# A change to a kernel

A Trainium2 kernel in raw Bass. Each change is traced through the code before it is run; then its result is given, and at the end why.

## The inputs

From the reference program:

~~~python
kernel_name = 'mk_cond_resid_d4_seqx_r8_6dbbe5'
~~~

The reference program's inputs, by name, type and shape:

~~~text
x: float32 [32, 32, 256]
cond_2048: float32 [32, 256]
L0_cond_coupling: float32 [256, 256]
L0_cond_bias: float32 [256]
L1_cond_W_ih: float32 [256, 768]
L1_cond_W_hh: float32 [256, 768]
L1_cond_b_ih: float32 [768]
L1_cond_b_hh: float32 [768]
L3_cond_rms_weight: float32 [256]
L3_cond_Wk: float32 [256, 256]
L3_cond_Wo: float32 [256, 256]
L3_cond_ln_gamma: float32 [256]
L3_cond_ln_beta: float32 [256]
~~~

## The kernel

This version passes the check below. Parts that the changes do not touch are left out, as marked.

~~~python
from contextlib import ExitStack
import numpy as np
import concourse.bass as bass
from concourse import mybir
F32 = mybir.dt.float32
BF16 = mybir.dt.bfloat16
F16 = mybir.dt.float16
I32 = mybir.dt.int32
ALU = mybir.AluOpType
ACT = mybir.ActivationFunctionType
AX_X = mybir.AxisListType.X
P = 128
B, T, N = 32, 32, 256
R = N // P
J = 4
W = R * B
TILES = B // 4
FIRST = 3
HALFWAY = 14
PEEL = 3
NBLK = 8
EPS = 1e-6
DT, EPSN, ALPHA, BETA, CLAMP = 0.01, 0.08, 0.7, 0.8, 20.0
C = 0.5 * DT
SHIFT = ALPHA / BETA
# ... lines 26 to 38 left out
PU = 2 * PNC[4]
K_ID, K_FEAT, K_IND, K_BD, K_HALF, K_END = 0, 128, 130, 162, 178, 182
def constants():
    k = np.zeros((P, K_END), np.float32)
    k[:, K_ID:K_ID + P] = np.eye(P)
    p = np.arange(P)
    for r in range(R):
        k[:, K_FEAT + r] = -(P * r + p)
    k[p, K_IND + (p // T) * NBLK + (p % T) // (T // NBLK)] = 1
    k[p, K_BD + p // NBLK] = 1
    k[:, K_HALF:K_HALF + 4] = -0.5
    bsel = np.zeros((P, P), np.float32)
    for part in range(3):
        for j in range(J):
            for s in range(2):
                bsel[32 * part + 2 * j + s, 32 * j:32 * j + 32] = 1
    return k, bsel
def build(nc, x, cond, coupling, l0_bias, w_ih, w_hh, b_ih, b_hh, rms_w, wk, wo, gamma, beta, konst, kbsel, out):
    with ExitStack() as ctx:
        def sb(name, shape, dt=F32):
            return ctx.enter_context(nc.sbuf_tensor(name, shape, dt))
        def ps(name, shape, dt=F32):
            return ctx.enter_context(nc.psum_tensor(name, shape, dt))
        def sem(name):
            return ctx.enter_context(nc.semaphore(name))
        kon = sb("kon", [P, K_END])
        bselw = sb("bselw", [P, P])
        bselb = sb("bselb", [P, P], BF16)
        coup = sb("coup", [P, R, N])
        cmax = sb("cmax", [P, 3])
        unit = sb("unit", [P, 4])
        w_hi = sb("w_hi", [P, R, R, P], F16)
        w_lo = sb("w_lo", [P, R, R, P], F16)
        condn = sb("condn", [B + 1, N])
        condT = sb("condT", [P, W])
        xfirst = sb("xfirst", [B, FIRST, N])
        xn = sb("xn", [P, TILES, N])
        xT = sb("xT", [P, T, W])
        drv = sb("drv", [P, T, W])
        drv3 = sb("drv3", [P, T, W])
        lb = sb("lb", [P, R])
# ... lines 80 to 99 left out
        lin4 = sb("lin4", [P, 2, W])
        linf = sb("linf", [P, 3, W])
        q1f = sb("q1f", [P, W])
        wih = sb("wih", [P, R, 3, N])
        whh = sb("whh", [P, R, 3, N])
        bsrc = sb("bsrc", [P, 4, 64])
        bres = sb("bres", [8, N])
        bprt = sb("bprt", [8, N], BF16)
        bmov = sb("bmov", [P, N], BF16)
# ... lines 109 to 122 left out
        ixb = sb("ixb", [P, B * N])
        dist = sb("dist", [P, R, N])
        hat = sb("hat", [P, B * R * N])
        wkn = sb("wkn", [P, 2, N])
        won = sb("won", [P, 2, N])
        wkT = sb("wkT", [P, 2, N])
        woT = sb("woT", [P, 2, N])
        rmsb = sb("rmsb", [P, N])
        qvb = sb("qvb", [P, N])
        qk = sb("qk", [P, N])
        gam = sb("gam", [P, N])
        bet = sb("bet", [P, N])
        x3 = xn
        x3b = drv[:, :, :].rearrange("p t w -> p (t w)").rearrange("p (g n) -> p g n", g=TILES)
        blk = sb("blk", [P, 2, N])
        blkT = sb("blkT", [P, 2, 2, P])
# ... lines 139 to 157 left out
        p_l0 = ps("p_l0", [P, 512])
        p_gru = [ps(f"p_gru{i}", [P, 512]) for i in range(2)]
        p_x = ps("p_x", [P, 512])
        p_x3 = ps("p_x3", [P, 4, 2, N])
        scratch = nc.dram_tensor("grid_scratch", [B, N], F32, kind="Internal").ap()
        ident = kon[:, K_ID:K_ID + P]
        coupT = (p_gru[0], p_x)
        ld_coup, ld_cond, ld_kon = sem("ld_coup"), sem("ld_cond"), sem("ld_kon")
        ld_grid, ld_ih, ld_hh, ld_bias, ld_att, ld_kb = sem("ld_grid"), sem("ld_ih"), sem("ld_hh"), sem("ld_bias"), sem("ld_att"), sem("ld_kb")
        ld_x = [sem(f"ld_x{i}") for i in range(2)]
        ld_first, ld_ix = sem("ld_first"), sem("ld_ix")
        zeroed, grid_step, grid_ready, grid_out = sem("zeroed"), sem("grid_step"), sem("grid_ready"), sem("grid_out")
        cmax_ready, cmax_psum, unit_ready, unit_step = (
            sem("cmax_ready"), sem("cmax_psum"), sem("unit_ready"), sem("unit_step"))
        coupT_psum, w_hi_ready, w_hi_act, w_ready, condT_psum, start_ready = (
            sem("coupT_psum"), sem("w_hi_ready"), sem("w_hi_act"), sem("w_ready"), sem("condT_psum"), sem("start_ready"))
        xT_psum, first_psum, first_ready, xT_ready, dbias_ready, drv_ready = (
            sem("xT_psum"), sem("first_psum"), sem("first_ready"), sem("xT_ready"), sem("dbias_ready"), sem("drv_ready"))
        part_ready, rest_ready, bias_ready, bias_act, qk_ready = sem("part_ready"), sem("rest_ready"), sem("bias_ready"), sem("bias_act"), sem("qk_ready")
        q_ready, q_kept, clipped, t_hi_ready, t_ready, t_lo_ready = (
            sem("q_ready"), sem("q_kept"), sem("clipped"), sem("t_hi_ready"), sem("t_ready"), sem("t_lo_ready"))
# ... lines 179 to 185 left out
        rn_ready, pre_ready, un_ready, hB_ready, hT_ready = (
            sem("rn_ready"), sem("pre_ready"), sem("un_ready"), sem("hB_ready"), sem("hT_ready"))
        dist_ready, hat_ready, mix_ready = sem("dist_ready"), sem("hat_ready"), sem("mix_ready")
        wT_psum, wT_ready = sem("wT_psum"), sem("wT_ready")
        x3_psum, x3_act, x3_dve, x3b_ready = sem("x3_psum"), sem("x3_act"), sem("x3_dve"), sem("x3b_ready")
        blk_psum, blk_ready, blkT_psum, blkT_ready = sem("blk_psum"), sem("blk_ready"), sem("blkT_psum"), sem("blkT_ready")
        key_psum, val_psum, val_ready, ss_ready, sc_ready, ms_ready, rs_ready, score_ready = (
# ... lines 193 to 198 left out
        LIN = ["pa", "l3", "pb", "l4a", "lfb", "l4b", "pc", "lfc", "pd"]
        def lin_count(t, name):
            return len(LIN) * t + LIN.index(name) + 1
        q_of = {1: q1, 2: q2, 3: q3, 4: q4h}
        q_psum = p_x[:, 0:W]
        CUBIC = {1: -C / 3, 2: -C / 3, 3: -C / 3, 4: -2 * C / 9}
        SELF = {1: 1.0, 2: 0.0, 3: 0.0, 4: 2 * LFC[4]}
        SOFT = 7
# ... lines 207 to 211 left out
        block = ctx.enter_context(nc.Block())
        @block.sync
        def _(sp):
            sp.dma_start(coup[:, :, :], coupling.rearrange("(r p) n -> p r n", r=R)).then_inc(ld_coup, 16)
            sp.dma_start(condn[0:B, :], cond).then_inc(ld_cond, 16)
            sp.dma_start(condn[B:B + 1, :], l0_bias.rearrange("(o n) -> o n", o=1)).then_inc(ld_cond, 16)
            sp.dma_start(xfirst[:, :, :], x[:, 0:FIRST, :]).then_inc(ld_first, 16)
            rows = x.rearrange("(g b) t n -> (b t) g n", b=4)
            for h in range(2):
                sp.dma_start(xn[:, 4 * h:4 * h + 4, :], rows[:, 4 * h:4 * h + 4, :]).then_inc(ld_x[h], 16)
            sp.wait_ge(zeroed, 1)
            bi = b_ih.rearrange("(g r j i) -> j g r i", g=3, r=R, j=J)
            bh = b_hh.rearrange("(g r j i) -> j (g r) i", g=3, r=R, j=J)
            bd = bsrc[:, :, :].rearrange("p g (r i) -> p g r i", r=R)
            sp.dma_start(bd[0:8:2, 0, :, :], bi[:, 2, :, :]).then_inc(ld_bias, 16)
            sp.dma_start(bd[0:8:2, 1:3, :, :], bi[:, 0:2, :, :]).then_inc(ld_bias, 16)
            sp.dma_start(bd[1:8:2, 1:4, :, :].rearrange("p g r i -> p (g r) i"), bh).then_inc(ld_bias, 16)
            sp.dma_start(bselw[:, :], kbsel).then_inc(ld_kb, 16)
            rows = w_ih.rearrange("(r p) m -> p r m", r=R)
            sp.dma_start(wih[:, :, 0, :], rows[:, :, 2 * N:3 * N]).then_inc(ld_ih, 16)
            sp.dma_start(wih[:, :, 1:3, :].rearrange("p r g n -> p r (g n)"), rows[:, :, 0:2 * N]).then_inc(ld_ih, 16)
            sp.dma_start(whh[:, :, :, :].rearrange("p r g n -> p r (g n)"),
                         w_hh.rearrange("(r p) m -> p r m", r=R)).then_inc(ld_hh, 16)
            sp.wait_ge(grid_ready, 1)
            sp.dma_start(scratch.rearrange("b (q f) -> (b q) f", f=64), gridx[:, :]).then_inc(grid_out, 16)
            sp.wait_ge(grid_out, 16)
            flat = scratch.rearrange("b n -> (b n)")
            for h in range(4):
                seg = B * N // 4
                sp.dma_start(ixb[:, seg * h:seg * (h + 1)],
                             flat[seg * h:seg * (h + 1)].partition_broadcast(P)).then_inc(ld_ix, 16)
            sp.dma_start(wkn[:, :, :], wk.rearrange("(c p) h -> p c h", p=P)).then_inc(ld_att, 16)
            sp.dma_start(won[:, :, :], wo.rearrange("(c p) h -> p c h", p=P)).then_inc(ld_att, 16)
            sp.dma_start(rmsb[:, :], rms_w.partition_broadcast(P)).then_inc(ld_att, 16)
            sp.dma_start(gam[:, :], gamma.partition_broadcast(P)).then_inc(ld_att, 16)
            sp.dma_start(bet[:, :], beta.partition_broadcast(P)).then_inc(ld_att, 16)
            sp.dma_start(qvb[:, :], cond[1, :].partition_broadcast(P)).then_inc(ld_att, 16)
            for g in (0, 1, 4, 5):
                if g < 2:
                    sp.wait_ge(y_pool, g + 1)
                else:
                    sp.wait_ge(y_dve, g + 1)
                sp.dma_start(out[4 * g:4 * g + 4, :, :].rearrange("b t n -> (b t) n"), yout[:, g, :]).then_inc(stored, 16)
            sp.wait_ge(stored, 16 * TILES)
        @block.scalar
        def _(act):
            act.dma_start(kon[:, :], konst).then_inc(ld_kon, 16)
            act.dma_start(gridn[:, :], cond.rearrange("b (q f) -> (b q) f", f=64)).then_inc(ld_grid, 16)
            act.wait_ge(condT_psum, 1)
            cp = p_l0[:, 0:R * (B + 1)].rearrange("p (r b) -> p r b", r=R)
            nc.scalar.copy(condT[:, :].rearrange("p (r b) -> p r b", r=R), cp[:, :, 0:B])
            nc.scalar.copy(lb[:, :].rearrange("p (r o) -> p r o", o=1), cp[:, :, B:B + 1]).then_inc(start_ready, 1)
            def x_bank(k):
                h, r = divmod(k, R)
                act.wait_ge(xT_psum, k + 1)
                nc.scalar.copy(xT[:, FIRST:T, 32 * r + 16 * h:32 * r + 16 * h + 16].rearrange("p t b -> p b t"),
                               p_x3[:, k, :, :].rearrange("p g n -> p (g n)").rearrange(
                                   "p (b t) -> p b t", t=T)[:, :, FIRST:T]).then_inc(xT_ready, 1)
            def scale_p(t, which):
                act.wait_ge(p_ready, t + 1)
                if which == "f":
                    nc.scalar.mul(gpf[:, :], pu[:, :], -PU * LFC[0]).then_inc(spf_ready, 1)
                elif which == 2:
                    nc.scalar.mul(gp[:, 0, :], pu[:, :], PU * C).then_inc(sp2_ready, 1)
                else:
                    nc.scalar.mul(gp[:, 1, :], pu[:, :], -PU * L3C[0]).then_inc(sp3_ready, 1)
                    nc.scalar.mul(gp[:, 2, :], pu[:, :], -PU * L4C[0]).then_inc(sp4_ready, 1)
# ... lines 279 to 281 left out
            def hat_weight(b, r):
                act.wait_ge(dist_ready, b * R + (r + 1))
                nc.scalar.activation(hat[:, bass.ds(b * R * N + r * N, N)], dist[:, r, :], ACT.Relu,
                                     bias=1.0, scale=-1.0).then_inc(hat_ready, 1)
            def bias_part(n):
                if n == 0:
                    act.wait_ge(zeroed, 3)
                    act.wait_ge(ld_bias, 48)
                    nc.scalar.copy(bmov[0:8, :], bsrc[0:8, :, :].rearrange("p g f -> p (g f)")).then_inc(part_ready, 1)
                else:
                    act.wait_ge(rest_ready, 1)
                    nc.scalar.copy(bprt[:, :], bres[:, :]).then_inc(part_ready, 1)
                    nc.scalar.copy(bmov[32:40, :], bres[:, :]).then_inc(bias_act, 1)
# ... lines 295 to 307 left out
            def step(t, network, gates, hats):
                u_parity[0] = t % 2
                for s in range(1, 5):
                    if network:
# ... lines 312 to 316 left out
                        if s == 1:
                            act.wait_ge(clipped, t + 1)
                            src = q1[:, :]
                        nc.scalar.activation(sq[:, :], src, ACT.Square, scale=scale).then_inc(sq_ready, 1)
                    if t == 0:
                        x_bank(s - 1)
                    if s == 1:
                        if gates:
                            gate_rz(t - 2)
# ... lines 326 to 348 left out
                        if network and t != T - 1:
                            scale_p(t + 1, 2)
                            scale_p(t + 1, 34)
            act.wait_ge(first_psum, 1)
            nc.scalar.copy(xT[:, 0:FIRST, :].rearrange("p t w -> p (t w)"), p_x3[:, 3, 0, 0:FIRST * W]).then_inc(first_ready, 1)
            scale_p(0, 2)
            scale_p(0, 34)
            act.wait_ge(coupT_psum, 1)
            act.wait_ge(unit_step, 4)
            nc.scalar.activation(w_hi[:, 1, :, :].rearrange("p b n -> p (b n)"), coupT[1][:, 0:N], ACT.Copy,
                                 scale=unit[:, 1:2]).then_inc(w_hi_act, 1)
            for t in range(PEEL):
                step(t, True, t >= 2, False)
# ... lines 362 to 375 left out
            hat_weight(T - 2, 0)
            hat_weight(T - 2, 1)
            hat_batch(T - 1)
            act.wait_ge(wT_psum, 1)
            nc.scalar.copy(wkT[:, :, :].rearrange("p c n -> p (c n)"), p_x[:, :]).then_inc(wT_ready, 1)
            act.wait_ge(wT_psum, 2)
            nc.scalar.copy(woT[:, :, :].rearrange("p c n -> p (c n)"), p_l0[:, :]).then_inc(wT_ready, 1)
            def sampled(g):
                act.wait_ge(x3_psum, g + 1)
                nc.scalar.copy(x3[:, g, :], p_x3[:, g % 4, g // 4, :]).then_inc(x3_act, 1)
# ... lines 386 to 402 left out
            def block_sums(h):
                act.wait_ge(blk_psum, h + 1)
                nc.scalar.copy(blk[:, h, :], p_x[:, 0:N]).then_inc(blk_ready, 1)
# ... lines 406 to 421 left out
                act.dma_start(out[4 * g:4 * g + 4, :, :].rearrange("b t n -> (b t) n"), yout[:, g, :]).then_inc(stored, 16)
        @block.tensor
        def _(pe):
            pe.wait_ge(ld_coup, 16)
            pe.wait_ge(ld_kon, 16)
            for rm in range(R):
                for rnn in range(R):
                    ins = nc.tensor.transpose(coupT[rm][:, rnn * P:rnn * P + P], coup[:, rnn, P * rm:P * rm + P], ident)
            ins.then_inc(coupT_psum, 1)
            pe.wait_ge(ld_cond, 32)
            for r in range(R):
                ins = nc.tensor.transpose(p_l0[:, (B + 1) * r:(B + 1) * (r + 1)], condn[:, P * r:P * r + P], kon[0:B + 1, K_ID:K_ID + B + 1])
            ins.then_inc(condT_psum, 1)
            pe.wait_ge(cmax_ready, 1)
            nc.tensor.matmul(p_gru[1][:, 0:P], cmax[:, 0:1].broadcast_to([P, P]), ident, start=True, stop=True).then_inc(cmax_psum, 1)
            pe.wait_ge(ld_first, 16)
            for r in range(R):
                for t in range(FIRST):
                    c0 = (R * t + r) * B
                    ins = nc.tensor.transpose(p_x3[:, 3, 0, c0:c0 + B], xfirst[:, t, P * r:P * r + P], kon[0:B, K_ID:K_ID + B])
            ins.then_inc(first_psum, 1)
            def x_bank(k):
                h, r = divmod(k, R)
                pe.wait_ge(ld_x[h], 16)
                if k == 3:
                    pe.wait_ge(first_ready, 1)
                for g in range(4):
                    ins = nc.tensor.transpose(p_x3[:, k, g // 2, P * (g % 2):P * (g % 2) + P],
                                              xn[:, 4 * h + g, P * r:P * r + P], ident)
                ins.then_inc(xT_psum, 1)
            x_bank(0)
            def couple(w, tt, first, last):
                for rnn in range(R):
                    for rm in range(R):
                        ins = nc.tensor.matmul(p_l0[:, 32 * rnn:32 * rnn + 32], w[:, rm, rnn, :], tt[:, 32 * rm:32 * rm + 32],
                                               start=first and rnn == 0 and rm == 0, stop=last and rm == R - 1,
                                               skip_group_check=True)
                return ins
            def gate_bias(par):
                nc.tensor.matmul(p_gru[par][:, 0:N], bselb[:, :], bmov[:, :], start=True, stop=False, skip_group_check=True)
            def gate_x(par, r):
                for j in range(J):
                    nc.tensor.matmul(p_gru[par][32 * j:32 * j + 32, 0:192], x1[:, par, 32 * r:32 * r + 32],
                                     wih[:, r, :, :].rearrange("p g (q i) -> p g q i", q=R)[:, :, :, 32 * j:32 * j + 32], start=False, stop=False, skip_group_check=True)
            def gate_h(par, r):
                for j in range(J):
                    ins = nc.tensor.matmul(p_gru[par][32 * j:32 * j + 32, 64:256], hT[:, 32 * r:32 * r + 32],
                                           whh[:, r, :, :].rearrange("p g (q i) -> p g q i", q=R)[:, :, :, 32 * j:32 * j + 32], start=False, stop=(r == R - 1),
                                           skip_group_check=True)
                if r == R - 1:
                    ins.then_inc(gate_psum, 1)
# ... lines 473 to 475 left out
            def step(t, network, products):
                par = (t - 1) % 2
                for s in range(1, 5):
                    if network:
                        pe.wait_ge(t_hi_ready, t * 4 + s)
                        if s > 1:
                            pe.wait_ge(q_kept, t * 3 + s - 1)
                        if t == 0 and s == 1:
                            pe.wait_ge(w_hi_ready, 1)
                            pe.wait_ge(w_hi_act, 1)
                        couple(w_hi, t_hi, True, False)
                        if t == 0 and s == 1:
                            pe.wait_ge(w_ready, 1)
                        couple(w_lo, t_hi, False, False)
                    if network:
                        pe.wait_ge(t_lo_ready, t * 4 + s)
                        couple(w_hi, t_lo, False, True).then_inc(coupled, 1)
                        if t == 0 and s < 4:
                            x_bank(s)
                    if s == 1 and products:
                        if t == 1:
                            pe.wait_ge(bias_ready, 1)
                            pe.wait_ge(bias_act, 2)
                        gate_bias(par)
                    if products:
                        if s == 1:
                            if t == 1:
                                pe.wait_ge(ld_ih, 16 * 2)
                            pe.wait_ge(x1_ready, t)
                            gate_x(par, 0)
                        if s == 2:
                            gate_x(par, 1)
                        if s == 3:
                            if t == 1:
                                pe.wait_ge(ld_hh, 16)
                            pe.wait_ge(hT_ready, t)
                            gate_h(par, 0)
                        if s == 4:
                            gate_h(par, 1)
            for t in range(T):
                step(t, True, t >= 1)
            step(T, False, True)
            pe.wait_ge(ld_att, 16 * 6)
            pe.wait_ge(q_ready, 4 * T + 1)
            for n, (src, dst) in enumerate(((wkn, p_x), (won, p_l0))):
                for ch in range(2):
                    for ck in range(2):
                        c0 = ch * N + ck * P
                        ins = nc.tensor.transpose(dst[:, c0:c0 + P], src[:, ck, P * ch:P * ch + P], ident)
                ins.then_inc(wT_psum, 1)
            def sample(g):
                pe.wait_ge(mix_ready, 4 * g + 4)
                if g >= 4:
# ... lines 529 to 534 left out
                                               start=(r == 0 and g < 4), stop=(r == R - 1), skip_group_check=True)
                ins.then_inc(x3_psum, 1)
            def block_sums(h):
                pe.wait_ge(wT_ready, 2)
                if h == 1:
                    pe.wait_ge(blk_ready, 1)
                for g in range(4 * h, 4 * h + 4):
# ... lines 542 to 595 left out
            attend(1)
        @block.gpsimd
        def _(pool):
            nc.gpsimd.memset(bsrc[:, :, :], 0.0).then_inc(zeroed, 1)
            nc.gpsimd.memset(bmov[:, :], 0.0).then_inc(zeroed, 1)
            nc.gpsimd.memset(score[:, :, :], 0.0).then_inc(zeroed, 1)
            pool.wait_ge(ld_grid, 16)
            nc.gpsimd.tensor_scalar(gridn[:, :], gridn[:, :], 1.0, 0.5 * (N - 1), ALU.add, ALU.mult).then_inc(grid_step, 1)
            pool.wait_ge(grid_step, 1)
            nc.gpsimd.tensor_scalar(gridx[:, :], gridn[:, :], 0.0, float(N - 1), ALU.max, ALU.min).then_inc(grid_ready, 1)
            pool.wait_ge(start_ready, 1)
            nc.gpsimd.tensor_scalar(pu[:, :], condT[:, :], -SHIFT, 1.0 / PU, ALU.add, ALU.mult).then_inc(p_ready, 1)
            for n, c in enumerate((C, C / 3)):
                ins = nc.gpsimd.tensor_scalar(dbias[:, n, :], lb[:, :], -SHIFT, c, ALU.add, ALU.mult)
            ins.then_inc(dbias_ready, 1)
            pool.wait_ge(dbias_ready, 1)
            pool.wait_ge(first_ready, 1)
            driven = [0]
            def drive(first, last, third):
                c, dst = ((C, drv), (C / 3, drv3))[third]
                for r in range(R):
                    ins = nc.gpsimd.tensor_scalar(dst[:, first:last, 32 * r:32 * r + 32], xT[:, first:last, 32 * r:32 * r + 32],
                                                  c, dbias[:, third, r:r + 1], ALU.mult, ALU.add)
                ins.then_inc(drv_ready, 1)
                driven[0] += 1
                pool.wait_ge(drv_ready, driven[0])
            def bias_rest(source, part, out_ap, signal):
                pool.wait_ge(part_ready, part)
                nc.gpsimd.tensor_tensor(out_ap, source, (bmov[0:8, :], bprt[:, :])[part - 1], ALU.subtract).then_inc(signal, 1)
# ... lines 625 to 627 left out
            def step(t, network, inputs, gates, hats):
                if network:
                    pool.wait_ge(sp3_ready, t + 1)
                    nc.gpsimd.tensor_tensor(z[:, 1, :], drv[:, t, :], gp[:, 1, :], ALU.subtract).then_inc(z3_ready, 1)
                pool.wait_ge(clipped, t + 1)
                if inputs:
                    if not network:
                        pool.wait_ge(x2_ready, t - 2)
                    nc.gpsimd.tensor_tensor(x1[:, (t - 1) % 2, :], xT[:, t - 1, :], q1[:, :], ALU.add).then_inc(x1_ready, 1)
                if network:
                    pool.wait_ge(sp4_ready, t + 1)
                    nc.gpsimd.tensor_tensor(z[:, 2, :], drv[:, t, :], gp[:, 2, :], ALU.subtract).then_inc(z4_ready, 1)
                    nc.gpsimd.tensor_scalar(q1f[:, :], q1[:, :], LFC[1], 0.0, ALU.mult, ALU.add).then_inc(q1f_ready, 1)
                    if t == 0:
                        drive(0, FIRST, 1)
                    pool.wait_ge(spf_ready, t + 1)
                    nc.gpsimd.tensor_tensor(zf[:, :], drv3[:, t, :], gpf[:, :], ALU.subtract).then_inc(zf_ready, 1)
                    pool.wait_ge(q1f_ready, t + 1)
                    pool.wait_ge(zf_ready, t + 1)
                    nc.gpsimd.tensor_tensor(linf[:, 0, :], zf[:, :], q1f[:, :], ALU.add).then_inc(lfa_ready, 1)
                if t == 0:
                    bias_rest(bsrc[0:8, :, :].rearrange("p g f -> p (g f)"), 1, bres[:, :], rest_ready)
                    pool.wait_ge(rest_ready, 1)
                    bias_rest(bres[:, :], 2, bmov[64:72, :], bias_ready)
                    pool.wait_ge(bias_ready, 1)
                if gates:
                    keep(t)
                if t == 1:
                    pool.wait_ge(xT_ready, 2 * R)
                    drive(FIRST, T, 0)
                elif t in (2, 3):
                    drive((FIRST, HALFWAY)[t - 2], (HALFWAY, T)[t - 2], 1)
                if hats:
                    add_identity(nc.gpsimd, pool, t - PEEL - 1)
                if gates:
                    mix(t)
                if network:
                    pool.wait_ge(lin_done, lin_count(t, "pd"))
                    nc.gpsimd.tensor_scalar(pu[:, :], pn[:, 1, :], (-CLAMP - SHIFT) / PU, (CLAMP - SHIFT) / PU,
                                            ALU.max, ALU.min).then_inc(p_ready, 1)
                    if t != T - 1:
                        z2(t + 1)
# ... lines 670 to 706 left out
            def plus_shifted(m):
                for g in (2 * m, 2 * m + 1):
                    pool.wait_ge(gam_pool, g + 1)
                    nc.gpsimd.tensor_tensor(yout[:, g, :], nrm[:, g, :], x3b[:, g, :], ALU.add).then_inc(y_pool, 1)
# ... lines 711 to 724 left out
        def _(dve):
            dve.wait_ge(ld_coup, 16)
            nc.vector.tensor_reduce(cmax[:, 0:1], coup[:, :, :].rearrange("p r n -> p (r n)"), AX_X, ALU.max,
                                    apply_absolute_value=True).then_inc(cmax_ready, 1)
            dve.wait_ge(start_ready, 1)
            nc.vector.tensor_copy(q1raw[:, :], condT[:, :]).then_inc(q_ready, 1)
            nc.vector.tensor_copy(q1[:, :], condT[:, :]).then_inc(clipped, 1)
            nc.vector.tensor_copy(hT[:, :], condT[:, :]).then_inc(hT_ready, 1)
# ... lines 733 to 741 left out
            nc.vector.reciprocal(unit[:, 1:2], unit[:, 0:1]).then_inc(unit_step, 1)
            nc.vector.tensor_scalar(unit[:, 2:3], unit[:, 0:1], C, None, ALU.mult)
            nc.vector.tensor_scalar(unit[:, 3:4], unit[:, 0:1], C / 3, None, ALU.mult).then_inc(unit_ready, 1)
            dve.wait_ge(coupT_psum, 1)
            dve.wait_ge(unit_step, 4)
            for rm in range(R):
                hi = w_hi[:, rm, :, :].rearrange("p b n -> p (b n)")
                if rm == 0:
                    nc.vector.tensor_scalar(hi, coupT[0][:, 0:N], unit[:, 1:2], None, ALU.mult).then_inc(w_hi_ready, 1)
                    dve.wait_ge(w_hi_ready, 1)
                else:
                    dve.wait_ge(w_hi_act, 1)
                ins = nc.vector.scalar_tensor_tensor(out=w_lo[:, rm, :, :].rearrange("p b n -> p (b n)"), in0=coupT[rm][:, 0:N],
                                                     scalar=unit[:, 1:2], in1=hi, op0=ALU.mult, op1=ALU.subtract)
            ins.then_inc(w_ready, 1)
            dve.wait_ge(unit_ready, 1)
# ... lines 758 to 862 left out
            def sampled(g):
                dve.wait_ge(x3_psum, g + 1)
                nc.vector.tensor_copy(x3[:, g, :], p_x3[:, g % 4, g // 4, :]).then_inc(x3_dve, 1)
# ... lines 866 to 869 left out
                nc.vector.tensor_tensor_reduce(out=junk[:, h, 1, :], in0=p_gru[h][:, 0:N], in1=qk[:, :], scale=1.0, scalar=0.0,
                                               op0=ALU.mult, op1=ALU.add, accum_out=sc[:, h:h + 1]).then_inc(sc_ready, 1)
            def scores_end(h):
                dve.wait_ge(zeroed, 3)
                dve.wait_ge(sc_ready, h + 1)
                dve.wait_ge(rs_ready, h + 1)
                nc.vector.tensor_tensor(score[:, h, 0:1], sc[:, h:h + 1], rs[:, h:h + 1], ALU.mult).then_inc(score_ready, 1)
# ... lines 877 to 923 left out
            def finish(g):
                dve.wait_ge(rstd_ready, g // 2 + 1)
                dve.wait_ge(x3b_ready, g + 1)
                dve.wait_ge(nrm_dve, g // 4 * 2 + g % 2 + 1)
                nc.vector.scalar_tensor_tensor(out=yout[:, g, :], in0=nrm[:, g, :], scalar=rstd[:, g:g + 1],
                                               in1=x3b[:, g, :], op0=ALU.mult, op1=ALU.add).then_inc(y_dve, 1)
# ... lines 930 to 966 left out
            finish(6)
            finish(7)
            plus_shifted(2)
_INS = ["x", "cond_2048", "L0_cond_coupling", "L0_cond_bias", "L1_cond_W_ih", "L1_cond_W_hh", "L1_cond_b_ih",
        "L1_cond_b_hh", "L3_cond_rms_weight", "L3_cond_Wk", "L3_cond_Wo", "L3_cond_ln_gamma", "L3_cond_ln_beta"]
def kernel(**inputs):
    import concourse.bacc as _bacc
    from concourse.bass_utils import run_bass_kernel_spmd as _run
    nc = _bacc.Bacc("TRN2", target_bir_lowering=False, num_devices=1)
    arrays, args = {}, []
    named = [(n, np.ascontiguousarray(inputs[n])) for n in _INS]
    named += list(zip(("const_tables", "const_bias_rows"), constants()))
    for name, a in named:
        arrays[f"in_{name}_dram"] = a
        args.append(nc.dram_tensor(f"in_{name}_dram", a.shape, mybir.dt.from_np(a.dtype), kind="ExternalInput").ap())
    res = nc.dram_tensor("out_0_dram", (B, T, N), F32, kind="ExternalOutput").ap()
    build(nc, *args, res)
    r = _run(nc, [arrays], core_ids=[0])
    return r.results[0]["out_0_dram"]
~~~

## The check

Each version is built for the chip and then run in the instruction-level simulator with its race detector on. The run must end, and the outputs must be finite and agree with the reference within bounds. A version can fail by a data race, a semaphore race, a deadlock, NaN or inf, wrong values, a read of memory that it has not written, or a refusal by the build. The simulator fills memory that was never written with NaN and refuses most reads of bytes that still belong to an earlier tile.

## Change 1, to the kernel above

~~~diff
--- before.py
+++ after.py
@@ -53,7 +53,7 @@
             for s in range(2):
                 bsel[32 * part + 2 * j + s, 32 * j:32 * j + 32] = 1
     return k, bsel
-def build(nc, x, cond, coupling, l0_bias, w_ih, w_hh, b_ih, b_hh, rms_w, wk, wo, gamma, beta, konst, kbsel, out):
+def build(nc, x, cond, cond_t, coup_t, l0_bias, w_ih, w_hh, gate_b, rms_w, wk_t, wo_t, gamma, beta, konst, kbsel, out):
     with ExitStack() as ctx:
         def sb(name, shape, dt=F32):
             return ctx.enter_context(nc.sbuf_tensor(name, shape, dt))
@@ -69,10 +69,8 @@
         unit = sb("unit", [P, 4])
         w_hi = sb("w_hi", [P, R, R, P], F16)
         w_lo = sb("w_lo", [P, R, R, P], F16)
-        condn = sb("condn", [B + 1, N])
         condT = sb("condT", [P, W])
-        xfirst = sb("xfirst", [B, FIRST, N])
-        xn = sb("xn", [P, TILES, N])
+        x3 = sb("x3", [P, TILES, N])
         xT = sb("xT", [P, T, W])
         drv = sb("drv", [P, T, W])
         drv3 = sb("drv3", [P, T, W])
@@ -100,9 +98,9 @@
         lin4 = sb("lin4", [P, 2, W])
         linf = sb("linf", [P, 3, W])
         q1f = sb("q1f", [P, W])
-        wih = sb("wih", [P, R, 3, N])
-        whh = sb("whh", [P, R, 3, N])
-        bsrc = sb("bsrc", [P, 4, 64])
+        wih = sb("wih", [P, R, J, 192])
+        whh = sb("whh", [P, R, J, 192])
+        bsrc = sb("bsrc", [8, N])
         bres = sb("bres", [8, N])
         bprt = sb("bprt", [8, N], BF16)
         bmov = sb("bmov", [P, N], BF16)
@@ -123,8 +121,6 @@
         ixb = sb("ixb", [P, B * N])
         dist = sb("dist", [P, R, N])
         hat = sb("hat", [P, B * R * N])
-        wkn = sb("wkn", [P, 2, N])
-        won = sb("won", [P, 2, N])
         wkT = sb("wkT", [P, 2, N])
         woT = sb("woT", [P, 2, N])
         rmsb = sb("rmsb", [P, N])
@@ -132,7 +128,6 @@
         qk = sb("qk", [P, N])
         gam = sb("gam", [P, N])
         bet = sb("bet", [P, N])
-        x3 = xn
         x3b = drv[:, :, :].rearrange("p t w -> p (t w)").rearrange("p (g n) -> p g n", g=TILES)
         blk = sb("blk", [P, 2, N])
         blkT = sb("blkT", [P, 2, 2, P])
@@ -161,18 +156,14 @@
         p_x3 = ps("p_x3", [P, 4, 2, N])
         scratch = nc.dram_tensor("grid_scratch", [B, N], F32, kind="Internal").ap()
         ident = kon[:, K_ID:K_ID + P]
-        coupT = (p_gru[0], p_x)
         ld_coup, ld_cond, ld_kon = sem("ld_coup"), sem("ld_cond"), sem("ld_kon")
         ld_grid, ld_ih, ld_hh, ld_bias, ld_att, ld_kb = sem("ld_grid"), sem("ld_ih"), sem("ld_hh"), sem("ld_bias"), sem("ld_att"), sem("ld_kb")
-        ld_x = [sem(f"ld_x{i}") for i in range(2)]
-        ld_first, ld_ix = sem("ld_first"), sem("ld_ix")
+        ld_x, ld_ix = sem("ld_x"), sem("ld_ix")
         zeroed, grid_step, grid_ready, grid_out = sem("zeroed"), sem("grid_step"), sem("grid_ready"), sem("grid_out")
         cmax_ready, cmax_psum, unit_ready, unit_step = (
             sem("cmax_ready"), sem("cmax_psum"), sem("unit_ready"), sem("unit_step"))
-        coupT_psum, w_hi_ready, w_hi_act, w_ready, condT_psum, start_ready = (
-            sem("coupT_psum"), sem("w_hi_ready"), sem("w_hi_act"), sem("w_ready"), sem("condT_psum"), sem("start_ready"))
-        xT_psum, first_psum, first_ready, xT_ready, dbias_ready, drv_ready = (
-            sem("xT_psum"), sem("first_psum"), sem("first_ready"), sem("xT_ready"), sem("dbias_ready"), sem("drv_ready"))
+        w_hi_ready, w_hi_act, w_ready = sem("w_hi_ready"), sem("w_hi_act"), sem("w_ready")
+        dbias_ready, drv_ready = sem("dbias_ready"), sem("drv_ready")
         part_ready, rest_ready, bias_ready, bias_act, qk_ready = sem("part_ready"), sem("rest_ready"), sem("bias_ready"), sem("bias_act"), sem("qk_ready")
         q_ready, q_kept, clipped, t_hi_ready, t_ready, t_lo_ready = (
             sem("q_ready"), sem("q_kept"), sem("clipped"), sem("t_hi_ready"), sem("t_ready"), sem("t_lo_ready"))
@@ -186,7 +177,6 @@
         rn_ready, pre_ready, un_ready, hB_ready, hT_ready = (
             sem("rn_ready"), sem("pre_ready"), sem("un_ready"), sem("hB_ready"), sem("hT_ready"))
         dist_ready, hat_ready, mix_ready = sem("dist_ready"), sem("hat_ready"), sem("mix_ready")
-        wT_psum, wT_ready = sem("wT_psum"), sem("wT_ready")
         x3_psum, x3_act, x3_dve, x3b_ready = sem("x3_psum"), sem("x3_act"), sem("x3_dve"), sem("x3b_ready")
         blk_psum, blk_ready, blkT_psum, blkT_ready = sem("blk_psum"), sem("blk_ready"), sem("blkT_psum"), sem("blkT_ready")
         key_psum, val_psum, val_ready, ss_ready, sc_ready, ms_ready, rs_ready, score_ready = (
@@ -212,26 +202,14 @@
         block = ctx.enter_context(nc.Block())
         @block.sync
         def _(sp):
-            sp.dma_start(coup[:, :, :], coupling.rearrange("(r p) n -> p r n", r=R)).then_inc(ld_coup, 16)
-            sp.dma_start(condn[0:B, :], cond).then_inc(ld_cond, 16)
-            sp.dma_start(condn[B:B + 1, :], l0_bias.rearrange("(o n) -> o n", o=1)).then_inc(ld_cond, 16)
-            sp.dma_start(xfirst[:, :, :], x[:, 0:FIRST, :]).then_inc(ld_first, 16)
-            rows = x.rearrange("(g b) t n -> (b t) g n", b=4)
-            for h in range(2):
-                sp.dma_start(xn[:, 4 * h:4 * h + 4, :], rows[:, 4 * h:4 * h + 4, :]).then_inc(ld_x[h], 16)
-            sp.wait_ge(zeroed, 1)
-            bi = b_ih.rearrange("(g r j i) -> j g r i", g=3, r=R, j=J)
-            bh = b_hh.rearrange("(g r j i) -> j (g r) i", g=3, r=R, j=J)
-            bd = bsrc[:, :, :].rearrange("p g (r i) -> p g r i", r=R)
-            sp.dma_start(bd[0:8:2, 0, :, :], bi[:, 2, :, :]).then_inc(ld_bias, 16)
-            sp.dma_start(bd[0:8:2, 1:3, :, :], bi[:, 0:2, :, :]).then_inc(ld_bias, 16)
-            sp.dma_start(bd[1:8:2, 1:4, :, :].rearrange("p g r i -> p (g r) i"), bh).then_inc(ld_bias, 16)
+            sp.dma_start(coup[:, :, :], coup_t).then_inc(ld_coup, 16)
+            sp.dma_start(lb[:, :], l0_bias).then_inc(ld_cond, 16)
+            sp.dma_start(xT[:, 0:FIRST, :], x[:, 0:FIRST, :]).then_inc(ld_x, 16)
+            sp.dma_start(xT[:, FIRST:T, :], x[:, FIRST:T, :]).then_inc(ld_x, 16)
+            sp.dma_start(bsrc[:, :], gate_b).then_inc(ld_bias, 16)
             sp.dma_start(bselw[:, :], kbsel).then_inc(ld_kb, 16)
-            rows = w_ih.rearrange("(r p) m -> p r m", r=R)
-            sp.dma_start(wih[:, :, 0, :], rows[:, :, 2 * N:3 * N]).then_inc(ld_ih, 16)
-            sp.dma_start(wih[:, :, 1:3, :].rearrange("p r g n -> p r (g n)"), rows[:, :, 0:2 * N]).then_inc(ld_ih, 16)
-            sp.dma_start(whh[:, :, :, :].rearrange("p r g n -> p r (g n)"),
-                         w_hh.rearrange("(r p) m -> p r m", r=R)).then_inc(ld_hh, 16)
+            sp.dma_start(wih[:, :, :, :], w_ih).then_inc(ld_ih, 16)
+            sp.dma_start(whh[:, :, :, :], w_hh).then_inc(ld_hh, 16)
             sp.wait_ge(grid_ready, 1)
             sp.dma_start(scratch.rearrange("b (q f) -> (b q) f", f=64), gridx[:, :]).then_inc(grid_out, 16)
             sp.wait_ge(grid_out, 16)
@@ -240,8 +218,8 @@
                 seg = B * N // 4
                 sp.dma_start(ixb[:, seg * h:seg * (h + 1)],
                              flat[seg * h:seg * (h + 1)].partition_broadcast(P)).then_inc(ld_ix, 16)
-            sp.dma_start(wkn[:, :, :], wk.rearrange("(c p) h -> p c h", p=P)).then_inc(ld_att, 16)
-            sp.dma_start(won[:, :, :], wo.rearrange("(c p) h -> p c h", p=P)).then_inc(ld_att, 16)
+            sp.dma_start(wkT[:, :, :], wk_t).then_inc(ld_att, 16)
+            sp.dma_start(woT[:, :, :], wo_t).then_inc(ld_att, 16)
             sp.dma_start(rmsb[:, :], rms_w.partition_broadcast(P)).then_inc(ld_att, 16)
             sp.dma_start(gam[:, :], gamma.partition_broadcast(P)).then_inc(ld_att, 16)
             sp.dma_start(bet[:, :], beta.partition_broadcast(P)).then_inc(ld_att, 16)
@@ -255,18 +233,9 @@
             sp.wait_ge(stored, 16 * TILES)
         @block.scalar
         def _(act):
+            act.dma_start(condT[:, :], cond_t).then_inc(ld_cond, 16)
             act.dma_start(kon[:, :], konst).then_inc(ld_kon, 16)
             act.dma_start(gridn[:, :], cond.rearrange("b (q f) -> (b q) f", f=64)).then_inc(ld_grid, 16)
-            act.wait_ge(condT_psum, 1)
-            cp = p_l0[:, 0:R * (B + 1)].rearrange("p (r b) -> p r b", r=R)
-            nc.scalar.copy(condT[:, :].rearrange("p (r b) -> p r b", r=R), cp[:, :, 0:B])
-            nc.scalar.copy(lb[:, :].rearrange("p (r o) -> p r o", o=1), cp[:, :, B:B + 1]).then_inc(start_ready, 1)
-            def x_bank(k):
-                h, r = divmod(k, R)
-                act.wait_ge(xT_psum, k + 1)
-                nc.scalar.copy(xT[:, FIRST:T, 32 * r + 16 * h:32 * r + 16 * h + 16].rearrange("p t b -> p b t"),
-                               p_x3[:, k, :, :].rearrange("p g n -> p (g n)").rearrange(
-                                   "p (b t) -> p b t", t=T)[:, :, FIRST:T]).then_inc(xT_ready, 1)
             def scale_p(t, which):
                 act.wait_ge(p_ready, t + 1)
                 if which == "f":
@@ -285,9 +254,9 @@
                                      bias=1.0, scale=-1.0).then_inc(hat_ready, 1)
             def bias_part(n):
                 if n == 0:
-                    act.wait_ge(zeroed, 3)
-                    act.wait_ge(ld_bias, 48)
-                    nc.scalar.copy(bmov[0:8, :], bsrc[0:8, :, :].rearrange("p g f -> p (g f)")).then_inc(part_ready, 1)
+                    act.wait_ge(zeroed, 2)
+                    act.wait_ge(ld_bias, 16)
+                    nc.scalar.copy(bmov[0:8, :], bsrc[:, :]).then_inc(part_ready, 1)
                 else:
                     act.wait_ge(rest_ready, 1)
                     nc.scalar.copy(bprt[:, :], bres[:, :]).then_inc(part_ready, 1)
@@ -318,8 +287,6 @@
                             act.wait_ge(clipped, t + 1)
                             src = q1[:, :]
                         nc.scalar.activation(sq[:, :], src, ACT.Square, scale=scale).then_inc(sq_ready, 1)
-                    if t == 0:
-                        x_bank(s - 1)
                     if s == 1:
                         if gates:
                             gate_rz(t - 2)
@@ -349,13 +316,10 @@
                         if network and t != T - 1:
                             scale_p(t + 1, 2)
                             scale_p(t + 1, 34)
-            act.wait_ge(first_psum, 1)
-            nc.scalar.copy(xT[:, 0:FIRST, :].rearrange("p t w -> p (t w)"), p_x3[:, 3, 0, 0:FIRST * W]).then_inc(first_ready, 1)
             scale_p(0, 2)
             scale_p(0, 34)
-            act.wait_ge(coupT_psum, 1)
             act.wait_ge(unit_step, 4)
-            nc.scalar.activation(w_hi[:, 1, :, :].rearrange("p b n -> p (b n)"), coupT[1][:, 0:N], ACT.Copy,
+            nc.scalar.activation(w_hi[:, 1, :, :].rearrange("p b n -> p (b n)"), coup[:, 1, :], ACT.Copy,
                                  scale=unit[:, 1:2]).then_inc(w_hi_act, 1)
             for t in range(PEEL):
                 step(t, True, t >= 2, False)
@@ -376,10 +340,6 @@
             hat_weight(T - 2, 0)
             hat_weight(T - 2, 1)
             hat_batch(T - 1)
-            act.wait_ge(wT_psum, 1)
-            nc.scalar.copy(wkT[:, :, :].rearrange("p c n -> p (c n)"), p_x[:, :]).then_inc(wT_ready, 1)
-            act.wait_ge(wT_psum, 2)
-            nc.scalar.copy(woT[:, :, :].rearrange("p c n -> p (c n)"), p_l0[:, :]).then_inc(wT_ready, 1)
             def sampled(g):
                 act.wait_ge(x3_psum, g + 1)
                 nc.scalar.copy(x3[:, g, :], p_x3[:, g % 4, g // 4, :]).then_inc(x3_act, 1)
@@ -422,34 +382,9 @@
                 act.dma_start(out[4 * g:4 * g + 4, :, :].rearrange("b t n -> (b t) n"), yout[:, g, :]).then_inc(stored, 16)
         @block.tensor
         def _(pe):
-            pe.wait_ge(ld_coup, 16)
             pe.wait_ge(ld_kon, 16)
-            for rm in range(R):
-                for rnn in range(R):
-                    ins = nc.tensor.transpose(coupT[rm][:, rnn * P:rnn * P + P], coup[:, rnn, P * rm:P * rm + P], ident)
-            ins.then_inc(coupT_psum, 1)
-            pe.wait_ge(ld_cond, 32)
-            for r in range(R):
-                ins = nc.tensor.transpose(p_l0[:, (B + 1) * r:(B + 1) * (r + 1)], condn[:, P * r:P * r + P], kon[0:B + 1, K_ID:K_ID + B + 1])
-            ins.then_inc(condT_psum, 1)
             pe.wait_ge(cmax_ready, 1)
             nc.tensor.matmul(p_gru[1][:, 0:P], cmax[:, 0:1].broadcast_to([P, P]), ident, start=True, stop=True).then_inc(cmax_psum, 1)
-            pe.wait_ge(ld_first, 16)
-            for r in range(R):
-                for t in range(FIRST):
-                    c0 = (R * t + r) * B
-                    ins = nc.tensor.transpose(p_x3[:, 3, 0, c0:c0 + B], xfirst[:, t, P * r:P * r + P], kon[0:B, K_ID:K_ID + B])
-            ins.then_inc(first_psum, 1)
-            def x_bank(k):
-                h, r = divmod(k, R)
-                pe.wait_ge(ld_x[h], 16)
-                if k == 3:
-                    pe.wait_ge(first_ready, 1)
-                for g in range(4):
-                    ins = nc.tensor.transpose(p_x3[:, k, g // 2, P * (g % 2):P * (g % 2) + P],
-                                              xn[:, 4 * h + g, P * r:P * r + P], ident)
-                ins.then_inc(xT_psum, 1)
-            x_bank(0)
             def couple(w, tt, first, last):
                 for rnn in range(R):
                     for rm in range(R):
@@ -462,11 +397,11 @@
             def gate_x(par, r):
                 for j in range(J):
                     nc.tensor.matmul(p_gru[par][32 * j:32 * j + 32, 0:192], x1[:, par, 32 * r:32 * r + 32],
-                                     wih[:, r, :, :].rearrange("p g (q i) -> p g q i", q=R)[:, :, :, 32 * j:32 * j + 32], start=False, stop=False, skip_group_check=True)
+                                     wih[:, r, j, :], start=False, stop=False, skip_group_check=True)
             def gate_h(par, r):
                 for j in range(J):
                     ins = nc.tensor.matmul(p_gru[par][32 * j:32 * j + 32, 64:256], hT[:, 32 * r:32 * r + 32],
-                                           whh[:, r, :, :].rearrange("p g (q i) -> p g q i", q=R)[:, :, :, 32 * j:32 * j + 32], start=False, stop=(r == R - 1),
+                                           whh[:, r, j, :], start=False, stop=(r == R - 1),
                                            skip_group_check=True)
                 if r == R - 1:
                     ins.then_inc(gate_psum, 1)
@@ -490,8 +425,6 @@
                     if network:
                         pe.wait_ge(t_lo_ready, t * 4 + s)
                         couple(w_hi, t_lo, False, True).then_inc(coupled, 1)
-                        if t == 0 and s < 4:
-                            x_bank(s)
                     if s == 1 and products:
                         if t == 1:
                             pe.wait_ge(bias_ready, 1)
@@ -500,7 +433,7 @@
                     if products:
                         if s == 1:
                             if t == 1:
-                                pe.wait_ge(ld_ih, 16 * 2)
+                                pe.wait_ge(ld_ih, 16)
                             pe.wait_ge(x1_ready, t)
                             gate_x(par, 0)
                         if s == 2:
@@ -517,12 +450,6 @@
             step(T, False, True)
             pe.wait_ge(ld_att, 16 * 6)
             pe.wait_ge(q_ready, 4 * T + 1)
-            for n, (src, dst) in enumerate(((wkn, p_x), (won, p_l0))):
-                for ch in range(2):
-                    for ck in range(2):
-                        c0 = ch * N + ck * P
-                        ins = nc.tensor.transpose(dst[:, c0:c0 + P], src[:, ck, P * ch:P * ch + P], ident)
-                ins.then_inc(wT_psum, 1)
             def sample(g):
                 pe.wait_ge(mix_ready, 4 * g + 4)
                 if g >= 4:
@@ -535,7 +462,6 @@
                                                start=(r == 0 and g < 4), stop=(r == R - 1), skip_group_check=True)
                 ins.then_inc(x3_psum, 1)
             def block_sums(h):
-                pe.wait_ge(wT_ready, 2)
                 if h == 1:
                     pe.wait_ge(blk_ready, 1)
                 for g in range(4 * h, 4 * h + 4):
@@ -596,20 +522,19 @@
             attend(1)
         @block.gpsimd
         def _(pool):
-            nc.gpsimd.memset(bsrc[:, :, :], 0.0).then_inc(zeroed, 1)
             nc.gpsimd.memset(bmov[:, :], 0.0).then_inc(zeroed, 1)
             nc.gpsimd.memset(score[:, :, :], 0.0).then_inc(zeroed, 1)
             pool.wait_ge(ld_grid, 16)
             nc.gpsimd.tensor_scalar(gridn[:, :], gridn[:, :], 1.0, 0.5 * (N - 1), ALU.add, ALU.mult).then_inc(grid_step, 1)
             pool.wait_ge(grid_step, 1)
             nc.gpsimd.tensor_scalar(gridx[:, :], gridn[:, :], 0.0, float(N - 1), ALU.max, ALU.min).then_inc(grid_ready, 1)
-            pool.wait_ge(start_ready, 1)
+            pool.wait_ge(ld_cond, 32)
             nc.gpsimd.tensor_scalar(pu[:, :], condT[:, :], -SHIFT, 1.0 / PU, ALU.add, ALU.mult).then_inc(p_ready, 1)
             for n, c in enumerate((C, C / 3)):
                 ins = nc.gpsimd.tensor_scalar(dbias[:, n, :], lb[:, :], -SHIFT, c, ALU.add, ALU.mult)
             ins.then_inc(dbias_ready, 1)
             pool.wait_ge(dbias_ready, 1)
-            pool.wait_ge(first_ready, 1)
+            pool.wait_ge(ld_x, 16)
             driven = [0]
             def drive(first, last, third):
                 c, dst = ((C, drv), (C / 3, drv3))[third]
@@ -646,14 +571,14 @@
                     pool.wait_ge(zf_ready, t + 1)
                     nc.gpsimd.tensor_tensor(linf[:, 0, :], zf[:, :], q1f[:, :], ALU.add).then_inc(lfa_ready, 1)
                 if t == 0:
-                    bias_rest(bsrc[0:8, :, :].rearrange("p g f -> p (g f)"), 1, bres[:, :], rest_ready)
+                    bias_rest(bsrc[:, :], 1, bres[:, :], rest_ready)
                     pool.wait_ge(rest_ready, 1)
                     bias_rest(bres[:, :], 2, bmov[64:72, :], bias_ready)
                     pool.wait_ge(bias_ready, 1)
                 if gates:
                     keep(t)
                 if t == 1:
-                    pool.wait_ge(xT_ready, 2 * R)
+                    pool.wait_ge(ld_x, 32)
                     drive(FIRST, T, 0)
                 elif t in (2, 3):
                     drive((FIRST, HALFWAY)[t - 2], (HALFWAY, T)[t - 2], 1)
@@ -726,7 +651,7 @@
             dve.wait_ge(ld_coup, 16)
             nc.vector.tensor_reduce(cmax[:, 0:1], coup[:, :, :].rearrange("p r n -> p (r n)"), AX_X, ALU.max,
                                     apply_absolute_value=True).then_inc(cmax_ready, 1)
-            dve.wait_ge(start_ready, 1)
+            dve.wait_ge(ld_cond, 32)
             nc.vector.tensor_copy(q1raw[:, :], condT[:, :]).then_inc(q_ready, 1)
             nc.vector.tensor_copy(q1[:, :], condT[:, :]).then_inc(clipped, 1)
             nc.vector.tensor_copy(hT[:, :], condT[:, :]).then_inc(hT_ready, 1)
@@ -742,16 +667,15 @@
             nc.vector.reciprocal(unit[:, 1:2], unit[:, 0:1]).then_inc(unit_step, 1)
             nc.vector.tensor_scalar(unit[:, 2:3], unit[:, 0:1], C, None, ALU.mult)
             nc.vector.tensor_scalar(unit[:, 3:4], unit[:, 0:1], C / 3, None, ALU.mult).then_inc(unit_ready, 1)
-            dve.wait_ge(coupT_psum, 1)
             dve.wait_ge(unit_step, 4)
             for rm in range(R):
                 hi = w_hi[:, rm, :, :].rearrange("p b n -> p (b n)")
                 if rm == 0:
-                    nc.vector.tensor_scalar(hi, coupT[0][:, 0:N], unit[:, 1:2], None, ALU.mult).then_inc(w_hi_ready, 1)
+                    nc.vector.tensor_scalar(hi, coup[:, 0, :], unit[:, 1:2], None, ALU.mult).then_inc(w_hi_ready, 1)
                     dve.wait_ge(w_hi_ready, 1)
                 else:
                     dve.wait_ge(w_hi_act, 1)
-                ins = nc.vector.scalar_tensor_tensor(out=w_lo[:, rm, :, :].rearrange("p b n -> p (b n)"), in0=coupT[rm][:, 0:N],
+                ins = nc.vector.scalar_tensor_tensor(out=w_lo[:, rm, :, :].rearrange("p b n -> p (b n)"), in0=coup[:, rm, :],
                                                      scalar=unit[:, 1:2], in1=hi, op0=ALU.mult, op1=ALU.subtract)
             ins.then_inc(w_ready, 1)
             dve.wait_ge(unit_ready, 1)
@@ -870,7 +794,7 @@
                 nc.vector.tensor_tensor_reduce(out=junk[:, h, 1, :], in0=p_gru[h][:, 0:N], in1=qk[:, :], scale=1.0, scalar=0.0,
                                                op0=ALU.mult, op1=ALU.add, accum_out=sc[:, h:h + 1]).then_inc(sc_ready, 1)
             def scores_end(h):
-                dve.wait_ge(zeroed, 3)
+                dve.wait_ge(zeroed, 2)
                 dve.wait_ge(sc_ready, h + 1)
                 dve.wait_ge(rs_ready, h + 1)
                 nc.vector.tensor_tensor(score[:, h, 0:1], sc[:, h:h + 1], rs[:, h:h + 1], ALU.mult).then_inc(score_ready, 1)
@@ -967,17 +891,45 @@
             finish(6)
             finish(7)
             plus_shifted(2)
-_INS = ["x", "cond_2048", "L0_cond_coupling", "L0_cond_bias", "L1_cond_W_ih", "L1_cond_W_hh", "L1_cond_b_ih",
-        "L1_cond_b_hh", "L3_cond_rms_weight", "L3_cond_Wk", "L3_cond_Wo", "L3_cond_ln_gamma", "L3_cond_ln_beta"]
+def rows_on_partitions(w):
+    return w.reshape(R, P, -1).transpose(1, 0, 2)
+def gate_weights(w, gates):
+    blocks = w.reshape(R, P, 3, R, J, 32)[:, :, gates]
+    return blocks.transpose(1, 0, 4, 2, 3, 5).reshape(P, R, J, 192)
+def gate_biases(b_ih, b_hh):
+    bi = b_ih.reshape(3, R, J, 32).transpose(2, 0, 1, 3)
+    bh = b_hh.reshape(3, R, J, 32).transpose(2, 0, 1, 3)
+    rows = np.zeros((J, 2, 4, R, 32), np.float32)
+    rows[:, 0, 0] = bi[:, 2]
+    rows[:, 0, 1:3] = bi[:, 0:2]
+    rows[:, 1, 1:4] = bh
+    return rows.reshape(8, N)
+def laid_out(i):
+    konst, bsel = constants()
+    return [
+        ("x", i["x"].reshape(B, T, R, P).transpose(3, 1, 2, 0).reshape(P, T, W)),
+        ("cond", i["cond_2048"]),
+        ("cond_t", i["cond_2048"].reshape(B, R, P).transpose(2, 1, 0).reshape(P, W)),
+        ("coup_t", rows_on_partitions(i["L0_cond_coupling"].T)),
+        ("l0_bias", i["L0_cond_bias"].reshape(R, P).T),
+        ("w_ih", gate_weights(i["L1_cond_W_ih"], [2, 0, 1])),
+        ("w_hh", gate_weights(i["L1_cond_W_hh"], [0, 1, 2])),
+        ("gate_b", gate_biases(i["L1_cond_b_ih"], i["L1_cond_b_hh"])),
+        ("rms_w", i["L3_cond_rms_weight"]),
+        ("wk_t", rows_on_partitions(i["L3_cond_Wk"].T)),
+        ("wo_t", rows_on_partitions(i["L3_cond_Wo"].T)),
+        ("gamma", i["L3_cond_ln_gamma"]),
+        ("beta", i["L3_cond_ln_beta"]),
+        ("const_tables", konst),
+        ("const_bias_rows", bsel),
+    ]
 def kernel(**inputs):
     import concourse.bacc as _bacc
     from concourse.bass_utils import run_bass_kernel_spmd as _run
     nc = _bacc.Bacc("TRN2", target_bir_lowering=False, num_devices=1)
     arrays, args = {}, []
-    named = [(n, np.ascontiguousarray(inputs[n])) for n in _INS]
-    named += list(zip(("const_tables", "const_bias_rows"), constants()))
-    for name, a in named:
-        arrays[f"in_{name}_dram"] = a
+    for name, a in laid_out({n: np.asarray(a) for n, a in inputs.items()}):
+        arrays[f"in_{name}_dram"] = a = np.ascontiguousarray(a)
         args.append(nc.dram_tensor(f"in_{name}_dram", a.shape, mybir.dt.from_np(a.dtype), kind="ExternalInput").ap())
     res = nc.dram_tensor("out_0_dram", (B, T, N), F32, kind="ExternalOutput").ap()
     build(nc, *args, res)
~~~

### Trace

1. Hunks in order.
- `build` signature: `cond_t`, `coup_t`, `gate_b`, `wk_t`, `wo_t` enter; the separate biases leave.
- SBUF: `condn`, `xfirst`, `xn`, `wkn`, `won` go; `x3` becomes its own buffer; `wih` and `whh` become `[P, R, J, 192]`; `bsrc` becomes `[8, N]`.
- Semaphores: `ld_x[0]`, `ld_x[1]` and `ld_first` become one `ld_x`; the transpose semaphores go.
- SP queue: one direct load per tensor, two for `xT`, both on `ld_x`.
- ACT: loads `condT` by DMA; the copies from PSUM go; `w_hi` row 1 is read from `coup`.
- PE: all layout transposes go; gate operands become `wih[:, r, j, :]` and `whh[:, r, j, :]`; `ld_ih` falls to 16.
- Pool: the `bsrc` memset goes; waits become `ld_cond` 32, `ld_x` 16, then `ld_x` 32.
- DVE: `ld_cond` 32, `coup` as source, `zeroed` 2.
- Host: layout functions.

2. Does `coup` hold what the old PSUM banks held? The old `coupT[rm][p, 128*rnn+q]` was the transpose of `coup[:, rnn, P*rm:...]`, so C[128*rnn+q, 128*rm+p]. `rows_on_partitions(C.T)` gives [p, rm, n] = C.T[128*rm+p, n], the same value. `cmax` now takes maxima over columns instead of rows. The matmul still spreads all 128 of them along each partition, so the global maximum is unchanged if the unseen reduction takes the maximum over them. The layouts match.

3. The host layout of `x`: reshape (32,32,2,128), transpose(3,1,2,0) gives [p, t, r, b], column 32r+b. The old bank copy put batch 16h+4g+b' at 32r+16h+4g+b', which agrees. `cond_t` is [p, r, b], and `l0_bias` is `[128, 2]`, the shape of `lb`.

4. Gate weights. A column is g*256 + q*128 + j*32 + i. `reshape(R, P, 3, R, J, 32)` names exactly those. After transpose(1,0,4,2,3,5) the axes are P, R, J, g, q, i, with 3*2*32 = 192. The old slice at j=0 had g, then q, then i in 0:32. Order [2,0,1] for `w_ih` equals the old placement of columns 2N:3N first; `w_hh` keeps [0,1,2]. For j=3, r=1 the moving operand is `[128,192]` into `0:192`, and `64:256` for h. Both fit.

5. Biases: `rows[:, 0, 0] = bi[:, 2]`, `rows[:, 0, 1:3] = bi[:, 0:2]`, `rows[:, 1, 1:4] = bh`, flattened to row 2j+s. The old DMAs wrote partitions 0:8:2 and 1:8:2 with the same g slots. Unfilled slots are host zeros, which replaces the removed memset. One DMA raises `ld_bias` to 16, and `bias_part(0)` waits 16. Pool reads `bsrc` after `part_ready` 1, which ACT gives after its own wait. Covered.

6. `zeroed`: two memsets now, total 2, and both printed waits ask for 2. That is the full total, so it cannot pass on one memset. SP no longer needs it, because nothing clears `bsrc`.

7. `wkT`, `woT`: the old `wkT[p, ch, 128*ck+q]` was wk[128*ck+q, 128*ch+p], equal to `wk.T` laid out by rows. Six DMAs still raise `ld_att` to 96, and PE waits `ld_att` 96 before sampling. The removed `wT_ready` wait in `block_sums` had also kept PE off `p_x` until ACT had copied it; that copy no longer exists. Remaining earlier readers of `p_x` are in partly left-out code, and PE still waits `q_ready` 4T+1 = 129.

8. `ld_cond`: `lb` on SP adds 16 and `condT` on ACT adds 16. Pool and DVE both wait 32, the whole total, so both transfers have landed. `ld_ih` and `ld_hh` have one DMA each and waits of 16.

9. `coup` read by ACT: `act.wait_ge(unit_step, 4)`. DVE produced that chain after `dve.wait_ge(ld_coup, 16)`, so the load is ordered before ACT. SBUF fp32 to F16 is legal on both engines. The DVE `scalar_tensor_tensor` has `coup`, `unit` and `hi` all starting at partition 0, so there is no quadrant mismatch. The PE `cmax` matmul needs `ident` and `cmax`; `ld_kon` 16 and `cmax_ready` 1 are waited.

10. `ld_x`. SP issues, with no wait between:
`sp.dma_start(xT[:, 0:FIRST, :], x[:, 0:FIRST, :]).then_inc(ld_x, 16)`
`sp.dma_start(xT[:, FIRST:T, :], x[:, FIRST:T, :]).then_inc(ld_x, 16)`
Pool then has `pool.wait_ge(ld_x, 16)`. Which increments can meet it? Both transfers have 128 partitions, so each runs on 16 engines and each engine posts +1 separately. The Trainium skill's DMA page says that two DMAs in flight on one semaphore let a wait for 16 pass before the first has fully landed, because the second one's early engine completions fill the count. For example, 15 engines of the first plus one of the second make 16. Completion is not FIFO per issuing engine either.

11. Does anything else hold Pool until the first load has landed? Before the wait Pool passes `ld_grid`, `grid_step`, `ld_cond` 32 and `dbias_ready`. `ld_cond` covers `lb`, issued before the `xT` loads, and `condT` on another queue. None follows from the first `xT` load. `drive` next reads `xT[:, first:last, ...]`; its first call is in left-out lines, but the printed `drive(0, FIRST, 1)` at t=0 reads slots 0 to 2. The only printed wait on `ld_x` before it is the one for 16. The kernel before had `ld_first` alone for these rows, then `ld_x[0]` and `ld_x[1]` apart, so no printed x wait there mixed two transfers.

12. The later wait, `pool.wait_ge(ld_x, 32)` at t=1, is the whole total and is sound. `drive(FIRST, T, 0)` and x1 from t=1 on then read settled bytes; x1 at t=1 reads slot 0, under the wait for 16 only if it comes before that line, which it does in `step`. The same weakness applies there.

13. Other partial counts: `ld_ix` has four DMAs on one semaphore, but its waits are in left-out lines and the change leaves them alone, so they decide nothing here. SBUF use shrinks: `condn`, `xfirst`, `wkn` and `won` go, so space is not at risk.

14. Weighing. Layouts, argument order and full-total waits hold. The one fault found is the partial wait `ld_x` 16 with 32 increments in flight. It is present on every schedule as an ambiguity of which increments meet the wait, while a stale read of `xT` slots 0 to 2 is only its possible consequence. The forecast is that the detector reports a semaphore race on `ld_x`, ahead of any data race or wrong value.

Verdict before the run: it fails with a semaphore race (chance of passing: 23 in 100).

### Result

The version failed with a semaphore race.

~~~text
SemaphoreRace: Pool (I-4003) waits for semaphore $109 ld_x >= 16, which can be met by SP (I-54) (incremented it to 16) and also by SP (I-55) (incremented it to 32): on hardware the wait may pass after either.
~~~

## Trying a fix

Steps 10 and 11 name this fault: I-54 and I-55 are SP's two `xT` loads, and I-4003 is Pool's `ld_x >= 16` on $109. The repair must give the first rows their own semaphore and lower the later wait to the remaining 16.

~~~diff
--- before.py
+++ after.py
@@ -159,5 +159,5 @@
         ld_coup, ld_cond, ld_kon = sem("ld_coup"), sem("ld_cond"), sem("ld_kon")
         ld_grid, ld_ih, ld_hh, ld_bias, ld_att, ld_kb = sem("ld_grid"), sem("ld_ih"), sem("ld_hh"), sem("ld_bias"), sem("ld_att"), sem("ld_kb")
-        ld_x, ld_ix = sem("ld_x"), sem("ld_ix")
+        ld_first, ld_x, ld_ix = sem("ld_first"), sem("ld_x"), sem("ld_ix")
         zeroed, grid_step, grid_ready, grid_out = sem("zeroed"), sem("grid_step"), sem("grid_ready"), sem("grid_out")
         cmax_ready, cmax_psum, unit_ready, unit_step = (
@@ -205,5 +205,5 @@
             sp.dma_start(coup[:, :, :], coup_t).then_inc(ld_coup, 16)
             sp.dma_start(lb[:, :], l0_bias).then_inc(ld_cond, 16)
-            sp.dma_start(xT[:, 0:FIRST, :], x[:, 0:FIRST, :]).then_inc(ld_x, 16)
+            sp.dma_start(xT[:, 0:FIRST, :], x[:, 0:FIRST, :]).then_inc(ld_first, 16)
             sp.dma_start(xT[:, FIRST:T, :], x[:, FIRST:T, :]).then_inc(ld_x, 16)
             sp.dma_start(bsrc[:, :], gate_b).then_inc(ld_bias, 16)
@@ -535,5 +535,5 @@
             ins.then_inc(dbias_ready, 1)
             pool.wait_ge(dbias_ready, 1)
-            pool.wait_ge(ld_x, 16)
+            pool.wait_ge(ld_first, 16)
             driven = [0]
             def drive(first, last, third):
@@ -579,5 +579,5 @@
                     keep(t)
                 if t == 1:
-                    pool.wait_ge(ld_x, 32)
+                    pool.wait_ge(ld_x, 16)
                     drive(FIRST, T, 0)
                 elif t in (2, 3):
~~~

Each semaphore now counts one DMA, so 16 on `ld_first` or `ld_x` means that load has landed. Pool passes both waits before reading the later slots. One semaphore is added where the change removed more, and a forgotten 32 would deadlock, but that wait is lowered too. The remaining risk is a second fault in left-out lines that the early stop hid, such as a wait once covered by a removed transpose; a pass is the likelier outcome. Chance of passing: 86 in 100.

The patched version passed the check.

The pass confirms that separate semaphores for the two `xT` loads remove the reported race and that no second fault shows in the simulator; the patched version was not run on a chip. The patch cures the fault: both waits now ask for the whole total of their semaphore. It keeps both loads in flight together and gives up no part of the new layouts. No other printed wait needs the same repair. The word "must" in the try is too strong: a wait for the full 32 ahead of the first `drive` would also have removed the race, but it would have held the work on the first rows behind the second load.

## Why change 1 failed

A wait for at least a count is sound here when every increment that it does not count is ordered after the wait, or after the increments that it counts. Those of the second `xT` load are ordered after neither, which is what the message reports; the Trainium skill's DMA page describes the same hazard on the chip. A chip could thus read stale bytes of `xT[:, 0:FIRST, :]`; not run. Before the change, `ld_first`, and after it `first_psum` and `first_ready`, protected these rows; the two `ld_x` semaphores covered the load behind the later ones.

The trace in hindsight. The forecast of the trace was right. Step 10 decided it, and step 11 found no other printed wait covering the first load. One clause of step 12 is false: it counts x1 at t=1 among the reads settled by the wait for 32. As the same step then notes, x1 at t=1 reads slot 0 before that line, under the wait for 16 only.

Step 11 rested partly on the left-out first call of `drive`, step 2 on the unseen reduction of `cmax`, and step 7 on partly left-out earlier readers of `p_x`. The patched version keeps the new layouts, the `zeroed` count of 2 and the removed transposes, so its pass settles the doubts of steps 2 and 7 for the simulator.

To carry over. When loads share one semaphore, compare every wait with all the increments that may have reached the semaphore by then. A wait for less than that total is sound if the increments that it does not count are ordered after the wait or after those that it counts; otherwise it may not say which load has landed.
